# A change to a kernel

A Trainium2 kernel in Tile. Each change is traced through the code before it is run; then its result is given, and at the end why.

## The inputs

From the reference program:

~~~python
kernel_name = 'mk_adj_preln_d2_adj_64_8a1050'
~~~

The reference program's inputs, by name, type and shape:

~~~text
x: float32 [4096, 64]
adj: float32 [4096, 4096]
L0_gnn_weight: float32 [64, 64]
L0_gnn_bias: float32 [64]
L1_gnn_weight: float32 [64, 64]
L1_gnn_bias: float32 [64]
~~~

## The kernel

This version passes the check below. Parts that the changes do not touch are left out, as marked.

~~~python
import math
from contextlib import ExitStack
import numpy as np
import concourse.bass as bass
import concourse.tile as tile
from concourse import mybir
from concourse.masks import make_identity, make_lower_triangular
from concourse._compat import with_exitstack
F32 = mybir.dt.float32
BF16 = mybir.dt.bfloat16
F8 = mybir.dt.float8e4
AF = mybir.ActivationFunctionType
ALU = mybir.AluOpType
AX = mybir.AxisListType
PSUM = bass.MemoryType.PSUM
P = 128
LN_EPS = 1e-5
MIN_NORM = 1e-15
DEG_MIN = 1e-8
MAX_NEIGH = 100.0
CLIP2 = 2.0 * math.atanh(float(np.float32(1.0 - 1e-5)))
HALF_CLIP2 = float(np.float32(CLIP2 / 2.0))
CLIP2 = 2.0 * HALF_CLIP2
U_MIN = 2e-4
U_SLOPE = 2.0 * (2.0 / 3.0 - 8.0 / 15.0 * U_MIN)
Y_MIN = 2.0 ** -24
B_MIN = 1e-7
LN_SHIFT = 34
LN2 = math.log(2.0)
BIG = 128.0
W_SHIFT = 26
# ... lines 32 to 34 left out
QB = 8
GRP = 16
CAND = 24
ELL = 8
EXTRA = 8
TAILW = CAND - ELL + EXTRA
SUB = 40
REST = 64
TB = 2
MAXT = 3
ROW1 = 4096.0
NH = 2
W8_SHIFT = 14
ONE = 14
LD = 3
DIG = 5
CNT0 = 288
MAX_DEG = 30
TANH_LOW = 0.09
TANH_C = [-1 / 3, 2 / 15, -17 / 315, 62 / 2835, -1382 / 155925, 21844 / 6081075]
TANH_TOP = 20.0
# ... lines 56 to 66 left out
):
    nc = tc.nc
    N, D = x.shape
    NB = N // P
    SB = 4
    SW = SB * P
    NS = NB // SB
    DA = D + 2
    x_v = x.rearrange("(b p) c -> p b c", p=P)
    out_v = out.rearrange("(b p) c -> p b c", p=P)
    const = ctx.enter_context(tc.tile_pool(name="const", bufs=1))
    maskp = ctx.enter_context(tc.tile_pool(name="mask", bufs=1))
    vp = ctx.enter_context(tc.tile_pool(name="vp", bufs=1, space=bass.MemoryType.DRAM))
    nc.scalar.preload_act_table_set("natural_log_exp_and_others")
    ident = const.tile([P, P], F32, name="ident")
    make_identity(nc, ident)
    ones = const.tile([P, P], F32, name="ones")
    nc.vector.memset(ones, 1.0)
    shp_c = const.tile([P, 1], F32, name="shp_c")
    nc.vector.memset(shp_c, 0.5 * LN_SHIFT * LN2)
    shm_c = const.tile([P, 1], F32, name="shm_c")
    nc.vector.memset(shm_c, -0.5 * LN_SHIFT * LN2)
    low_c = const.tile([P, 1], F32, name="low_c")
    nc.vector.memset(low_c, U_SLOPE * U_MIN)
    one_deg = const.tile([P, D + 3], BF16, name="one_deg")
    nc.vector.memset(one_deg, 0.0)
    nc.vector.memset(one_deg[:, D + 2 : D + 3], 1.0)
    ident_b = const.tile([P, P], BF16, name="ident_b")
    nc.vector.tensor_copy(ident_b, ident)
    w0_sb = const.tile([D, D], F32, name="w0_sb")
    nc.scalar.dma_start(out=w0_sb, in_=w0)
    w1_sb = const.tile([D, D], F32, name="w1_sb")
    nc.scalar.dma_start(out=w1_sb, in_=w1)
    b0_sb = const.tile([P, D], F32, name="b0_sb")
    nc.scalar.dma_start(out=b0_sb, in_=b0.partition_broadcast(P))
    b1_sb = const.tile([P, D], F32, name="b1_sb")
    nc.scalar.dma_start(out=b1_sb, in_=b1.partition_broadcast(P))
    def cols(t, n=D):
        return t.unsqueeze(2).to_broadcast([t.shape[0], t.shape[1], n])
    def layernorm_relu(pool, xin, h, sq):
        mean = pool.tile([P, NB], F32, name="ln_mean")
        ve = pool.tile([P, NB], F32, name="ln_ve")
        r = pool.tile([P, NB], F32, name="ln_r")
        t = pool.tile([P, NB], F32, name="ln_t")
# ... lines 111 to 123 left out
    masks = [maskp.tile([P, NB, SW], F8, name=f"mask{s}") for s in range(NS)]
    v_dram = vp.tile([N, D], F32, name="v_dram")
    with ExitStack() as l0:
        keep = l0.enter_context(tc.tile_pool(name="keep", bufs=1))
        hb = keep.tile([P, NB, DA + 1], F32, name="hb")
        lhs = keep.tile([DA, N], F32, name="lhs")
        bv = keep.tile([P, NB], F32, name="bv")
        ab = keep.tile([P, NB], F32, name="ab")
        rb = keep.tile([P, NB], F32, name="rb")
        sg = keep.tile([P, NB], F32, name="sg")
        nsg = keep.tile([P, NB], F32, name="nsg")
        kap = keep.tile([P, NB], F32, name="kap")
        with tc.tile_pool(name="prep", bufs=1) as prep, tc.tile_pool(
            name="prep_ps", bufs=2, space=PSUM
        ) as pps:
            xin = prep.tile([P, NB, D], F32, name="xin")
            nc.sync.dma_start(out=xin, in_=x_v)
            h = prep.tile([P, NB, D], F32, name="h")
            sq = prep.tile([P, NB, D], F32, name="sq")
            x2 = prep.tile([P, NB], F32, name="x2")
# ... lines 144 to 159 left out
            for g in range(NS):
                tp = pps.tile([P, SW], F32, name="tp")
# ... lines 162 to 164 left out
        adjp = l0.enter_context(tc.tile_pool(name="adjp", bufs=4))
        work = l0.enter_context(tc.tile_pool(name="work", bufs=4))
        work3 = l0.enter_context(tc.tile_pool(name="work3", bufs=3))
        work2 = l0.enter_context(tc.tile_pool(name="work2", bufs=2))
        side = l0.enter_context(tc.tile_pool(name="side", bufs=2))
        fin = l0.enter_context(tc.tile_pool(name="fin", bufs=1))
        ps_u = l0.enter_context(tc.tile_pool(name="ps_u", bufs=2, space=PSUM))
        ps_a = l0.enter_context(tc.tile_pool(name="ps_a", bufs=2, space=PSUM))
        ps_g = l0.enter_context(tc.tile_pool(name="ps_g", bufs=2, space=PSUM))
        ps_m = l0.enter_context(tc.tile_pool(name="ps_m", bufs=2, space=PSUM))
        def group(s):
            hb2 = fin.tile([P, SB, DA], F32, name="hb2")
# ... lines 177 to 180 left out
            tp = ps_m.tile([P, SW], F32, name="mi")
            for k in range(SB):
                nc.tensor.transpose(tp[0:DA, bass.ts(k, P)], hb2[:, k, :], ident)
            rhs = side.tile([DA, SW], F32, name="rhs")
            nc.scalar.copy(rhs, tp[0:DA, :])
            sp = ps_m.tile([P, SW], F32, name="mi")
            for k in range(SB):
                dg = fin.tile([P, P], F32, name="dg")
                b = s * SB + k
                nc.vector.tensor_scalar(dg, ident, sg[:, b : b + 1], None, ALU.mult)
                nc.tensor.matmul(sp[:, bass.ts(k, P)], lhsT=ones, rhs=dg, start=True, stop=True)
            sgb = side.tile([P, SW], BF16, name="sgb")
            nc.scalar.copy(sgb, sp)
            return {
                "rhs": rhs,
                "sgb": sgb,
                "g": ps_g.tile([P, SW], F32, name="g"),
            }
        def load(s, j):
            a_sb = adjp.tile([P, SB, P], F32, name="a_sb")
            nc.sync.dma_start(
                out=a_sb,
                in_=adj[bass.ts(s, SW), bass.ts(j, P)].rearrange("(b p) f -> p b f", p=P),
            )
            return a_sb
        def distance(t):
            j, gr = t["j"], t["gr"]
            u_ps = ps_u.tile([P, SW], F32, name="u_ps")
# ... lines 209 to 211 left out
            t["u"] = u = work.tile([P, SW], F32, name="u")
            t["q"] = q = work3.tile([P, SW], F32, name="q")
            t["d"] = d = work3.tile([P, SW], F32, name="d")
            t["r"] = r = work.tile([P, SW], F32, name="r")
# ... lines 216 to 222 left out
        def sum_roots(t):
            nc.gpsimd.tensor_tensor(t["u"], t["u"], t["q"], ALU.add)
        def arcsinh(t):
            nc.scalar.activation(t["u"], t["u"], AF.Ln, bias=1.0, scale=2.0)
        def clip(t):
            j, u, q = t["j"], t["u"], t["q"]
            nc.vector.tensor_scalar(
                q, t["gr"]["sgb"], nsg[:, j : j + 1], HALF_CLIP2, ALU.mult, ALU.add
            )
            nc.vector.scalar_tensor_tensor(u, u, CLIP2, q, ALU.min, ALU.max)
        def weigh_edges(t):
            nc.gpsimd.tensor_tensor(t["r"], t["u"], t["r"], ALU.mult)
            nc.gpsimd.tensor_tensor(t["r"], t["r"], t["d"], ALU.add)
        def transpose(t):
            a_ps = ps_a.tile([P, SW], BF16, name="a_ps")
            upper = t["a"].bitcast(BF16)
            for k in range(SB):
                nc.tensor.transpose(a_ps[:, bass.ts(k, P)], upper[:, k, 1 : 2 * P : 2], ident_b)
            nc.scalar.activation(masks[t["s"]][:, t["j"], :], a_ps, AF.Copy, saturate=False)
        def aggregate(t):
            s, j, r = t["s"], t["j"], t["r"]
            at = masks[s][:, j, :]
            g = t["gr"]["g"][0 : DA + 1, :]
            nc.tensor.matmul(g, lhsT=one_deg, rhs=at, start=(j == 0), stop=False)
            nc.vector.tensor_tensor(r, at, r, ALU.mult)
            nc.tensor.matmul(g, lhsT=hb[:, j, :], rhs=r, start=False, stop=(j == NB - 1))
        def finish(s, gr):
            bs = bass.ts(s, SB)
            gs = fin.tile([DA + 1, SW], F32, name="gs")
            nc.scalar.copy(gs, gr["g"][0 : DA + 1, :])
            gp = ps_m.tile([P, SW], F32, name="mi")
# ... lines 254 to 256 left out
            gc = fin.tile([P, SB, DA + 1], F32, name="gc")
            nc.vector.tensor_copy(gc, gpv)
            kd = fin.tile([P, SB], F32, name="kd")
            av = fin.tile([P, SB], F32, name="av")
            dt = fin.tile([P, SB], F32, name="dt")
            tmp = fin.tile([P, SB, D], F32, name="tmp")
# ... lines 263 to 280 left out
            tp = ps_m.tile([P, SW], F32, name="mi")
            for k in range(SB):
                nc.tensor.transpose(tp[0:D, bass.ts(k, P)], tmp[:, k, :], ident)
            at = fin.tile([DA + 1, SW], F32, name="gs")
            nc.scalar.copy(at[0:D, :], tp[0:D, :])
            tr = ps_m.tile([P, SW], F32, name="mi")
# ... lines 287 to 326 left out
    l1 = ctx.enter_context(tc.tile_pool(name="l1", bufs=1))
    x1 = l1.tile([P, NB, D], F32, name="x1")
    sup = l1.tile([P, NB, 2 * D], BF16, name="sup")
    sup3 = l1.tile([P, NB, D], BF16, name="sup3")
    tri_f = l1.tile([P, P], F32, name="tri_f")
    make_lower_triangular(nc, tri_f, val=1.0, diag=False)
    nc.vector.scalar_tensor_tensor(tri_f, ident, -BIG, tri_f, ALU.mult, ALU.add)
    before = l1.tile([P, P], BF16, name="before")
    nc.vector.tensor_copy(before, tri_f)
    rest = l1.tile([P, P], BF16, name="rest")
    nc.vector.tensor_scalar(rest, tri_f, -1.0, 1.0, ALU.mult, ALU.add)
    w_c = l1.tile([P, 1], F32, name="w_c")
    nc.vector.memset(w_c, -(BIG + W_SHIFT) * LN2)
    pair = l1.tile([P, D], F32, name="pair")
    nc.vector.tensor_tensor(pair, ident[:, 0:D], ident[:, D : 2 * D], ALU.add)
    rows = l1.tile([P, NB], mybir.dt.int32, name="rows")
    nc.gpsimd.iota(rows, pattern=[[P, NB]], base=0, channel_multiplier=1)
    with tc.tile_pool(name="mid", bufs=1) as mid, tc.tile_pool(name="mid2", bufs=2) as mid2, tc.tile_pool(
        name="mid_ps", bufs=2, space=PSUM
    ) as mps:
        nc.sync.dma_start(out=x1, in_=x_v)
        h = mid.tile([P, NB, D], F32, name="h1")
        sq = mid.tile([P, NB, D], F32, name="sq1")
        vn = mid.tile([P, NB], F32, name="vn")
        th = mid.tile([P, NB], F32, name="th")
        v_all = mid.tile([P, NB, D], F32, name="v_all")
# ... lines 353 to 369 left out
        for g in range(NS):
            bs = bass.ts(g, SB)
            tp = mps.tile([P, SW], F32, name="tp1")
            for k in range(SB):
                nc.tensor.transpose(tp[0:D, bass.ts(k, P)], h[:, g * SB + k, :], ident)
            ht = mid2.tile([D, SW], F32, name="ht")
            nc.scalar.copy(ht, tp[0:D, :])
            sp = mps.tile([P, SB, D], F32, name="sp1")
            for k in range(SB):
                nc.tensor.matmul(
                    sp[:, k, :], lhsT=ht[:, bass.ts(k, P)], rhs=w1_sb, start=True, stop=True
                )
            res = mid2.tile([P, SB, D], F32, name="res")
            nc.vector.tensor_copy(res, sp)
            parts = [sup[:, bs, 0:D], sup[:, bs, D : 2 * D], sup3[:, bs, :]]
            for n, part in enumerate(parts):
# ... lines 386 to 389 left out
    wk = ctx.enter_context(tc.tile_pool(name="wk", bufs=8))
    fk = ctx.enter_context(tc.tile_pool(name="fk", bufs=2))
    def write(s, o_ps, pool):
        bs = bass.ts(s, SB)
        ot = fk.tile([P, SW], F32, name="ot")
        nc.scalar.mul(ot, o_ps, 2.0**W_SHIFT)
        rp = pool.tile([P, SW], F32, name=f"t{s % 4}")
# ... lines 397 to 401 left out
        o_sb = fk.tile([P, SB, D], F32, name="o_sb")
        nc.vector.tensor_tensor(o_sb, rpv, x1[:, bs, :], ALU.add)
        nc.sync.dma_start(out=out_v[:, bs, :], in_=o_sb)
    for half in range(2):
        with tc.tile_pool(name=f"ps_t{half}", bufs=1, space=PSUM) as ps_t, tc.tile_pool(
            name=f"ps_o{half}", bufs=1, space=PSUM
        ) as ps_o:
            groups = range(half * 4, half * 4 + 4)
            t_ps = {s: ps_t.tile([P, SW], F32, name=f"t{s % 4}") for s in groups}
            o_ps = {s: ps_o.tile([P, SW], F32, name=f"o{s % 4}") for s in groups}
            def gather(j, ws):
                for s, w in ws.items():
                    nc.tensor.matmul(
# ... lines 415 to 425 left out
            with tc.manual_schedule():
                prev = None
                for j in reversed(range(NB)):
# ... lines 429 to 437 left out
                    if prev is not None:
                        gather(*prev)
                    ws = {}
                    for s in groups:
                        ws[s] = wk.tile([P, SW], BF16, name="w")
# ... lines 443 to 453 left out
                    prev = (j, ws)
                gather(*prev)
            for s in groups:
                write(s, o_ps[s], ps_t)
@with_exitstack
def kernel_body(
# ... lines 460 to 468 left out
):
    nc = tc.nc
    N, D = x.shape
    NB = N // P
    NQ = NB // QB
    QR = QB * P
    DT = D + 1
    JH = NB // NH
    HC = N // NH
    NG = N // GRP
    GB = P // GRP
    NSL = 2 * ELL + MAXT * TB
    SB = 4
    SW = SB * P
# ... lines 483 to 485 left out
    def nodes(v, b, n):
        h, j = divmod(b, JH)
        return v[:, h, j : j + n, :]
    dram = ctx.enter_context(tc.tile_pool(name="dram", bufs=1, space=bass.MemoryType.DRAM))
    tab_d = dram.tile([N, DT], F32, name="tab_d")
    hp_d = dram.tile([P, NB, 3 * DT], BF16, name="hp_d")
    tl_d = [dram.tile([QB, P, TAILW], F32, name=f"tl_d{q}") for q in range(NQ)]
    ta_d = [dram.tile([P, SUB], F32, name=f"ta_d{q}") for q in range(NQ)]
    flag_d = dram.tile([1, 1], I32, name="flag_d")
    tab_v = tab_d.rearrange("(p b) c -> p b c", b=NB)
    with ExitStack() as fast:
        fast.enter_context(tc.block(name="lists", schedule_with_timeline_sim=True))
        const = fast.enter_context(tc.tile_pool(name="const", bufs=1))
        maskp = fast.enter_context(tc.tile_pool(name="mask", bufs=1))
        nc.scalar.preload_act_table_set("natural_log_exp_and_others")
        ident = const.tile([P, P], F32, name="ident")
        make_identity(nc, ident)
        ident_b = const.tile([P, P], BF16, name="ident_b")
        nc.vector.tensor_copy(ident_b, ident)
        shp_c = const.tile([P, 1], F32, name="shp_c")
        nc.vector.memset(shp_c, 0.5 * LN_SHIFT * LN2)
        shm_c = const.tile([P, 1], F32, name="shm_c")
        nc.vector.memset(shm_c, -0.5 * LN_SHIFT * LN2)
        w_c = const.tile([P, 1], F32, name="w_c")
        nc.vector.memset(w_c, (W8_SHIFT + 1) * LN2)
        b0_sb = const.tile([P, D], F32, name="b0_sb")
        nc.scalar.dma_start(out=b0_sb, in_=b0.partition_broadcast(P))
        b1_sb = const.tile([P, D], F32, name="b1_sb")
        nc.scalar.dma_start(out=b1_sb, in_=b1.partition_broadcast(P))
        w0_sb = const.tile([D, D], F32, name="w0_sb")
        nc.scalar.dma_start(out=w0_sb, in_=w0)
        w1_sb = const.tile([D, D], F32, name="w1_sb")
        nc.scalar.dma_start(out=w1_sb, in_=w1)
        w1n_sb = const.tile([D, D], F32, name="w1n_sb")
        nc.vector.tensor_scalar(w1n_sb, w1_sb, -1.0, None, ALU.mult)
        tri = const.tile([P, P], BF16, name="tri")
        ones_b = const.tile([P, P], BF16, name="ones_b")
        nc.vector.memset(ones_b, 1.0)
        last = const.tile([P, P], F8W, name="last")
        part_i = const.tile([P, 1], I32, name="part_i")
        nc.gpsimd.iota(part_i, pattern=[[0, 1]], base=0, channel_multiplier=1)
        grp_i = const.tile([P, 1], I32, name="grp_i")
        nc.vector.tensor_scalar(grp_i, part_i, GB - 1, None, ALU.bitwise_and)
        grp = const.tile([P, 1], F32, name="grp")
        nc.vector.tensor_copy(grp, grp_i)
        col8_i = const.tile([P, GB], I32, name="col8_i")
        nc.gpsimd.iota(col8_i, pattern=[[1, GB]], base=0, channel_multiplier=0)
        gm = const.tile([P, GB], F32, name="gm")
        nc.vector.tensor_scalar(gm, col8_i, grp, None, ALU.is_equal)
        pw_i = const.tile([P, 1], I32, name="pw_i")
# ... lines 536 to 538 left out
        pk = const.tile([P, 2, 32], BF16, name="pk")
        nc.vector.memset(pk, 0.0)
        nc.vector.tensor_scalar(pk[:, 0, 0:GB], gm, pw_i.bitcast(F32), None, ALU.mult)
        gn = const.tile([1, CNT0 + NH * 32], BF16, name="gn")
        ones_r = const.tile([1, P], BF16, name="ones_r")
        nc.vector.memset(ones_r, 1.0)
        ones_c = const.tile([P, 1], F32, name="ones_c")
        nc.vector.memset(ones_c, 1.0)
        row_b = const.tile([P, 1], F32, name="row_b")
        nc.vector.tensor_copy(row_b, part_i)
        nc.vector.tensor_scalar(row_b, row_b, ROW1, ROW1 - NG, ALU.mult, ALU.add)
        row128 = const.tile([P, P], BF16, name="row128")
        full = const.tile([P, NQ, 6], F32, name="full")
        nc.vector.memset(full, 0.0)
        bv = const.tile([P, NB], F32, name="bv")
        kap = const.tile([P, NB], F32, name="kap")
        srb = const.tile([P, NB], F32, name="srb")
        deg = const.tile([P, NB], F32, name="deg")
        ell_v = const.tile([P, NB, ELL], F32, name="ell_v")
        ell_i = const.tile([P, NB, ELL], I32, name="ell_i")
        tail_i = const.tile([P, NB, TB], I32, name="tail_i")
        tail_r = const.tile([P, NB, TB], F32, name="tail_r")
        acc = const.tile([P, NB, D], F32, name="acc")
        def cols(t, n=D):
            return t.unsqueeze(2).to_broadcast([t.shape[0], t.shape[1], n])
        def layernorm_relu(pool, xin, h, sq):
            nb = xin.shape[1]
            mean = pool.tile([P, nb], F32, name="ln_mean")
            ve = pool.tile([P, nb], F32, name="ln_ve")
            r = pool.tile([P, nb], F32, name="ln_r")
            t = pool.tile([P, nb], F32, name="ln_t")
# ... lines 570 to 582 left out
        def tanh_over(pool, s):
            rn, n, th, p = (pool.tile(list(s.shape), F32, name=f"th_{k}") for k in "rntp")
# ... lines 585 to 607 left out
        masks = [maskp.tile([P, NB, QR], F8W, name=f"mask{q}") for q in range(NQ)]
        adjp = fast.enter_context(tc.tile_pool(name="adjp", bufs=1))
        room = adjp.tile([P, LD * HC], F32, name="room")
        lst = fast.enter_context(tc.tile_pool(name="lst", bufs=1))
        prep = fast.enter_context(tc.tile_pool(name="prep", bufs=2))
# ... lines 613 to 623 left out
        f_i = late2[:, NG : NG + 32].bitcast(I32)
        nc.gpsimd.iota(f_i, pattern=[[1, 32]], base=0, channel_multiplier=0)
        pf_i = late2[:, NG + 32 : NG + 33].bitcast(I32)
        pf = late2[:, NG + 33 : NG + 34]
        nc.vector.tensor_scalar(pf_i, part_i, 31, None, ALU.bitwise_and)
        nc.vector.tensor_copy(pf, pf_i)
        pd_i = late2[:, NG + 34 : NG + 35].bitcast(I32)
        nc.vector.tensor_scalar(pd_i, part_i, 5, None, ALU.logical_shift_right)
        nc.vector.tensor_scalar(pd_i, pd_i, DIG, 127 + ONE, ALU.mult, ALU.add)
        nc.vector.tensor_scalar(pd_i, pd_i, 23, None, ALU.logical_shift_left)
        f_e = late2[:, NG + 64 : NG + 96]
        nc.vector.tensor_scalar(f_e, f_i, pf, None, ALU.is_equal)
        nc.vector.tensor_scalar(pk[:, 1, :], f_e, pd_i.bitcast(F32), None, ALU.mult)
        row_i = late2[:, 2 * NG : 2 * NG + P].bitcast(I32)
        nc.gpsimd.iota(row_i, pattern=[[1, P]], base=1, channel_multiplier=0)
        nc.vector.tensor_copy(row128, row_i)
        tri_f = late2[:, 2 * NG + P : 2 * NG + 2 * P]
        make_lower_triangular(nc, tri_f, val=1.0, diag=True)
        nc.vector.tensor_copy(tri, tri_f)
        nc.vector.tensor_scalar(
            last,
            ident[:, P - 1 : P].to_broadcast([P, P]),
            2.0 ** (W8_SHIFT + 1),
            None,
            ALU.mult,
            saturate=False,
        )
        late = masks[NQ - 1].bitcast(F32).rearrange("p b c -> p (b c)")
        def part(at, n):
            return late[:, at : at + NB * n].rearrange("p (b c) -> p b c", c=n)
        xin = part(0, D)
        tab = part(NB * D, DT)
        sq = part(NB * (D + DT), D)
        halves = [slice(n * JH, (n + 1) * JH) for n in range(NH)]
        for n, bs in enumerate(halves):
            nc.sync.dma_start(out=xin[:, bs], in_=x_v[:, n])
        for bs in halves:
            h, sqh = tab[:, bs, 1:DT], sq[:, bs]
            x2, ab, sg = (prep.tile([P, JH], F32, name=n) for n in ("x2", "ab", "sg"))
            layernorm_relu(prep, xin[:, bs], h, sqh)
            nc.scalar.activation(sqh, h, AF.Square)
            nc.vector.tensor_reduce(x2, sqh, AX.X, ALU.add)
            nc.vector.tensor_scalar(bv[:, bs], x2, -1.0, 1.0, ALU.mult, ALU.add)
            nc.vector.tensor_scalar(ab, bv[:, bs], -1.0, None, ALU.mult)
            nc.vector.scalar_tensor_tensor(ab, bv[:, bs], B_MIN, ab, ALU.max, ALU.max)
            nc.vector.reciprocal(ab, ab)
            nc.vector.tensor_scalar(sg, bv[:, bs], 0.0, 2.0, ALU.is_ge, ALU.mult)
            nc.vector.scalar_tensor_tensor(srb[:, bs], sg, -1.0, ab, ALU.add, ALU.mult)
            nc.vector.tensor_copy(tab[:, bs, 0], srb[:, bs])
            nc.gpsimd.dma_start(out=tab_v[:, bs], in_=tab[:, bs])
        def expanded():
            nc.vector.tensor_scalar(kap, bv, MIN_NORM, 0.5, ALU.max, ALU.mult)
            hp = masks[NQ - 2].bitcast(BF16).rearrange("p b c -> p (b c)")[:, 0 : NB * 3 * DT]
            hp = hp.rearrange("p (b n c) -> p b n c", n=3, c=DT)
            for n in range(3):
                nc.vector.tensor_copy(hp[:, :, n, :], tab)
                if n < 2:
                    nc.vector.tensor_tensor(tab, tab, hp[:, :, n, :], ALU.subtract)
            nc.sync.dma_start(out=hp_d, in_=hp.rearrange("p b n c -> p b (n c)"))
        def start_out():
            nc.scalar.copy(acc, b1_sb.unsqueeze(1).to_broadcast([P, NB, D]))
        gp = fast.enter_context(tc.tile_pool(name="gp", bufs=2))
        blk = fast.enter_context(tc.tile_pool(name="blk", bufs=1))
        blk2 = fast.enter_context(tc.tile_pool(name="blk2", bufs=2))
        yp = fast.enter_context(tc.tile_pool(name="yp", bufs=3))
        mid = fast.enter_context(tc.tile_pool(name="mid", bufs=1))
        ps_a = fast.enter_context(tc.tile_pool(name="ps_a", bufs=2, space=PSUM))
        ps_w = fast.enter_context(tc.tile_pool(name="ps_w", bufs=2, space=PSUM))
        ps_t = fast.enter_context(tc.tile_pool(name="ps_t", bufs=1, space=PSUM))
        ps_o = fast.enter_context(tc.tile_pool(name="ps_o", bufs=1, space=PSUM))
        ps_s = fast.enter_context(tc.tile_pool(name="ps_s", bufs=1, space=PSUM))
        ps_m = fast.enter_context(tc.tile_pool(name="ps_m", bufs=1, space=PSUM))
        EARLY = {"middle":30,"search":30,"fetch_words":30,"tail_rows":30,"differ":30,"weigh":30,"total":30,"total_tail":30,"ell_lists":30,"tail_split":20,"tail_first":20,"tail_second":20,"gather":30,"fetch":30}
        st = {}
        groups = [(0, 8), (8, 8), (16, 8), (24, 6), (30, 2)]
        sums = [(0, 16, (0, 1)), (16, 7, (2,)), (23, 6, (3,)), (29, 3, (4,))]
        def bf(at, n):
            return room[:, at : at + n // 2].bitcast(BF16)
        W3 = 3 * D
        sup, o = [], 0
        for c, (_, nb, _) in enumerate(sums):
            n = nb + (c == len(sums) - 1)
            sup.append(bf(o, n * W3).rearrange("p (b c) -> p b c", c=W3))
            o += n * W3 // 2
        hx = []
        for _ in range(2):
            hx.append((room[:, o : o + QB * DT], room[:, o + QB * DT : o + QB * DT + SW]))
            o += QB * DT + SW
        ht_w = room[0:D, o : o + SW + P]
        o += SW + P
        ht_first = room[0:D, o : o + P]
        ones_f = room[D : D + 1, o : o + P]
        ht_shift = room[0:D, o + P : o + 2 * P + 1]
        assert o + 2 * P < LD * HC
        def load(rb, h, n):
            k = (NH * rb + h) % LD
            a_sb = room[:, k * HC : (k + 1) * HC]
            if n == 0:
                for m in range(2):
                    nc.sync.dma_start(
                        out=a_sb[:, bass.ts(m, HC // 2)],
                        in_=adj_v[rb // JH, rb % JH, :, h * HC + m * HC // 2 : h * HC + (m + 1) * HC // 2],
                    )
            a_ps = ps_a.tile([P, QB, P], BF16, name="a_ps")
            upper = a_sb.bitcast(BF16)
            for k in range(QB):
                e = 2 * (QB * n + k) + 1
                nc.tensor.transpose(a_ps[:, k, :], upper[:, e : 2 * HC : 2 * JH], ident_b)
            q, b = divmod(rb, QB)
            j0 = h * JH + n * QB
            nc.scalar.activation(
                masks[q][:, j0 : j0 + QB, bass.ts(b, P)],
                a_ps,
                AF.Copy,
                scale=2.0**-ONE,
                saturate=False,
            )
        def pack(rb, h, n):
            q, b = divmod(rb, QB)
            if h == 0 and n == 0:
                st["words", rb] = ps_w.tile([P, SW], F32, name="words")
                nc.tensor.matmul(
                    st["words", rb][:, 0 : CNT0 + 32 * NH],
                    lhsT=ones_r,
                    rhs=gn,
                    start=True,
                    stop=True,
                )
            words = st["words", rb]
            for j in range(h * JH + n * QB, h * JH + n * QB + QB):
                w = words[:, j * GB : j * GB + 32]
                w = bass.AP(
                    w.tensor, w.offset, [w.ap[0], [CNT0 + 32 * h - j * GB, 2], [1, 32]]
                )
                nc.tensor.matmul(
                    w,
                    lhsT=masks[q][:, j, bass.ts(b, P)],
                    rhs=pk,
                    start=False,
                    stop=True,
                    skip_group_check=True,
                )
        def fetch_words(rb):
            st["wsb", rb] = lst.tile([P, NG], F32, name="wsb")
            nc.scalar.copy(st["wsb", rb], st["words", rb][:, 0:NG])
            if rb % 2 == 0:
                st["cn", rb // 2] = lst.tile([P, 2, NH * 32], F32, name="cn")
            nc.scalar.copy(
                st["cn", rb // 2][:, rb % 2, :], st["words", rb][:, CNT0 : CNT0 + 32 * NH]
            )
        def counts(rb):
            cn = st["cn", rb // 2].bitcast(I32).rearrange("p r (h f) -> p (r h) f", h=NH)
            dg = lst.tile([P, 2 * NH, P // 32, 32], I32, name="dg")
            for d in range(P // 32):
# ... lines 778 to 780 left out
            db = st["db", rb // 2] = lst.tile([P, 2 * NH, P], BF16, name="db")
# ... lines 782 to 788 left out
        def seeds(rb):
            q, b = divmod(rb, QB)
            db = st["db", rb // 2]
            rp = ps_t.tile([P, NH, 2, P], BF16, name="t")
            for r in range(2):
                for h in range(NH):
                    nc.tensor.transpose(rp[:, h, r, :], db[:, r * NH + h, :], ident_b)
            rt = lst.tile([P, NH, 2 * P], BF16, name="rt")
            nc.scalar.copy(rt, rp.rearrange("p h r i -> p h (r i)"))
            t = ps_t.tile([P, NH, 2 * P], F32, name="t")
# ... lines 799 to 806 left out
        def search(rb):
            q, b = divmod(rb, QB)
            if b == 0:
                st["cand", q] = lst.tile([P, QB, CAND], F32, name="cand")
            src = st["wsb", rb]
            for r in range(CAND // 8):
                top = st["cand", q][:, b, r * 8 : r * 8 + 8]
                nc.vector.max(out=top, in_=src)
                if r < CAND // 8 - 1:
                    nc.vector.match_replace(
                        out=src, in_to_replace=top, in_values=src, imm_value=0.0
                    )
        def ell_lists(rb, nb):
            q, b = divmod(rb, QB)
            w = st["cand", q][:, b : b + nb, 0:ELL]
            r2 = slice(rb, rb + nb)
            ci = lst.tile([P, 4, ELL], I32, name="ci4")[:, 0:nb]
            e = lst.tile([P, 4, ELL], I32, name="e4")[:, 0:nb]
            kk = lst.tile([P, 4, ELL], F32, name="kk4")[:, 0:nb]
            t = lst.tile([P, 4, ELL], F32, name="t4")[:, 0:nb]
# ... lines 827 to 833 left out
        def tail_split(q):
            cand = st["cand", q]
            fl = full[:, q, :]
            bs = bass.ts(q, QB)
            nc.vector.tensor_reduce(fl[:, 0:1], cand[:, :, CAND - 1], AX.X, ALU.max)
            nc.vector.tensor_scalar(fl[:, 0:1], fl[:, 0:1], 1.0 / NG, None, ALU.mult)
            NC = QB * CAND
            scr = blk.tile([P, NSL, DT], F32, name="d").rearrange("p s c -> p (s c)")
# ... lines 842 to 865 left out
            ex = lst.tile([P, QB, EXTRA], F32, name="ex")
# ... lines 867 to 871 left out
            tl = lst.tile([P, QB, TAILW], F32, name="tl")
            NL = CAND - ELL
# ... lines 874 to 880 left out
        def tail_first(q):
            ti = lst.tile([P, 8 * TAILW], F32, name="tl")
# ... lines 883 to 885 left out
            ta = lst.tile([P, SUB], F32, name="ta")
# ... lines 887 to 894 left out
            tac = lst.tile([P, 4, SUB // 4], F32, name="tac")
            nc.vector.tensor_copy(tac, ta.rearrange("p (m k) -> p k m", k=4))
            nc.sync.dma_start(out=ta_d[q], in_=tac.rearrange("p k m -> p (k m)"))
        def tail_second(q):
            M = SUB // 4
            GW = P // 8
            tb_i = lst.tile([4 * QB, GW * M], F32, name="tb_i")
# ... lines 902 to 907 left out
            tb = lst.tile([4 * QB, REST], F32, name="tb")
# ... lines 909 to 916 left out
            lt = lst.tile([32, REST], F32, name="lt")
            nc.vector.transpose(lt, tb)
            lv = lt.rearrange("p (s t n b) -> p s n b t", s=2, t=TB, n=2)
            li = lst.tile([P, QB, TB], I32, name="li")
# ... lines 921 to 928 left out
        def fetch(u):
            rb = u["ell"]
            hi = blk2.tile([P, 2, DT], F32, name="hi")
            u["hi"] = hi[:, :, 1:DT]
            nc.scalar.dma_start(out=hi, in_=tab_v[:, rb : rb + 2, :])
            if u["tail"]:
                t0, nt = u["tail"]
                u["mr"] = blk.tile([P, MAXT * TB, P], F32, name="mr")
# ... lines 937 to 941 left out
        def gather(u):
            rb = u["ell"]
            g = u["g"] = gp.tile([P, NSL, DT], F32, name="g")
# ... lines 945 to 956 left out
        def tail_rows(u):
# ... lines 958 to 961 left out
            oh = u["oh"] = blk.tile([P, MAXT * TB, P], BF16, name="oh")
# ... lines 963 to 971 left out
            mp = ps_m.tile([P, MAXT * TB, P], BF16, name="mi")
# ... lines 973 to 976 left out
            sel = u["sel"] = ps_s.tile([P, MAXT * TB, DT], F32, name="sel")
# ... lines 978 to 987 left out
        def differ(u):
            g, rb, ns = u["g"], u["ell"], u["ns"]
            d = u["d"] = blk.tile([P, NSL, DT], F32, name="d")
# ... lines 991 to 996 left out
            w = u["w"] = blk.tile([P, NSL], F32, name="w")
# ... lines 998 to 1009 left out
            rj = u["rj"] = blk.tile([P, NSL], F32, name="rj")
            wn = w[:, 0:ns]
            nc.scalar.activation(rj[:, 0:ns], wn, AF.Abs)
            s1 = u["s1"] = blk.tile([P, NSL], F32, name="s1")
            s2 = u["s2"] = blk.tile([P, NSL], F32, name="s2")
# ... lines 1015 to 1019 left out
        def weigh(u, stage):
            d, ns = u["d"], u["ns"]
            if stage == 0:
                for n in ("u", "q_", "r", "dd"):
                    u[n] = blk.tile([P, NSL], F32, name=n)
# ... lines 1025 to 1041 left out
            else:
                nc.vector.scalar_tensor_tensor(uu, uu, CLIP2, s2, ALU.min, ALU.max)
                nc.vector.tensor_tensor(r, uu, r, ALU.mult)
                nc.vector.scalar_tensor_tensor(r, dd, U_SLOPE * U_MIN, r, ALU.add, ALU.add)
                nc.vector.tensor_tensor(r, r, rj, ALU.mult)
        def total(u):
            d, rb, ns, r = (u[k] for k in ("d", "ell", "ns", "r"))
            q, b = divmod(rb, QB)
            if b == 0:
                st["y", q] = yp.tile([P, QB, DT], F32, name="y")
            if ns > E2:
                t0, nt = u["tail"]
                mr = u["mr"]
                for k in range(nt * TB):
                    nc.scalar.activation(
                        mr[:, k, :], u["oh"][:, k, :], AF.Copy, scale=r[:, E2 + k : E2 + k + 1]
                    )
                ag = u["ag"] = ps_s.tile([P, MAXT * TB, DT], F32, name="sel")
                for k in range(nt * TB):
                    nc.tensor.matmul(
                        ag[:, k // TB, :], lhsT=mr[:, k, :], rhs=d[:, E2 + k, :],
                        start=(k % TB == 0), stop=(k % TB == TB - 1),
                    )
            re = r[:, 0:E2]
            nc.vector.scalar_tensor_tensor(
                re, ell_v[:, rb : rb + 2].rearrange("p b s -> p (b s)"), 0.0, re,
                ALU.is_gt, ALU.mult,
            )
            nc.vector.tensor_tensor(d[:, 0:E2], d[:, 0:E2], cols(re, DT), ALU.mult)
            sv = d[:, 0:E2].rearrange("p (b s) c -> p b s c", b=2)
            for n in (4, 2, 1):
                dst = sv[:, :, 0:n] if n > 1 else st["y", q][:, b : b + 2, :].unsqueeze(2)
                nc.vector.tensor_tensor(dst, sv[:, :, 0:n], sv[:, :, n : 2 * n], ALU.add)
        def total_tail(u):
            if u["tail"]:
                t0, nt = u["tail"]
                q, b = divmod(t0, QB)
                y = st["y", q][:, b : b + nt, :]
                nc.vector.tensor_tensor(y, y, u["ag"][:, 0:nt], ALU.add)
        def transposed(src, ht):
            n = src.shape[1]
            tp = ps_o.tile([P, SW], F32, name="o")
            for k in range(n):
                nc.tensor.transpose(tp[0:D, bass.ts(k, P)], src[:, k, :], ident)
            nc.scalar.copy(ht[:, 0 : n * P], tp[0:D, 0 : n * P])
        def middle(m, stage):
            b0, nb = groups[m]
            bs = slice(b0, b0 + nb)
            y = st["y", b0 // QB][:, b0 % QB : b0 % QB + nb, :]
            v = y[:, :, 0:D]
            hq, xq = (
                t[:, 0 : nb * D].rearrange("p (b c) -> p b c", b=nb) for t in hx[m % 2]
            )
            if stage == 0:
                if m == 0:
                    nc.vector.memset(ones_f, 1.0)
                hi = hx[m % 2][0][:, 0 : nb * DT].rearrange("p (b c) -> p b c", b=nb)
                nc.sync.dma_start(out=hi, in_=tab_v[:, bs, :])
                hi = hi[:, :, 1:DT]
                nc.sync.dma_start(out=xq, in_=nodes(x_v, b0, nb))
                kd = mid.tile([P, QB], F32, name="kd")[:, 0:nb]
                ka = mid.tile([P, QB], F32, name="ka")[:, 0:nb]
                nc.vector.tensor_scalar(kd, deg[:, bs], DEG_MIN, None, ALU.max)
                nc.vector.reciprocal(kd, kd)
                nc.vector.tensor_tensor(kd, kd, kap[:, bs], ALU.mult)
                nc.vector.tensor_tensor(ka, kd, bv[:, bs], ALU.mult)
                nc.vector.tensor_tensor(kd, kd, y[:, :, D], ALU.mult)
                nc.vector.tensor_tensor(v, v, cols(ka), ALU.mult)
                nc.vector.tensor_tensor(hi, hi, cols(kd), ALU.mult)
                nc.vector.tensor_tensor(v, v, hi, ALU.subtract)
            elif stage == 1:
                ht = hx[m % 2][0][0:D, :]
                sp = st["sp", m] = ps_t.tile([P, QB, D], F32, name="t")
                nc.tensor.matmul(
                    sp[:, 0:nb, :],
                    lhsT=ones_f,
                    rhs=b0_sb[D : D + 1].unsqueeze(1).to_broadcast([1, nb, D]),
                    start=True,
                    stop=True,
                )
                for g in range(0, nb, SB):
                    n = min(SB, nb - g)
                    transposed(v[:, g : g + n, :], ht)
                    for k in range(n):
                        nc.tensor.matmul(
                            sp[:, g + k, :], lhsT=ht[:, bass.ts(k, P)], rhs=w0_sb,
                            start=False, stop=True, skip_group_check=True,
                        )
            elif stage == 2:
                vn = mid.tile([P, QB], F32, name="vn")[:, 0:nb]
                sp = st["sp", m][:, 0:nb, :]
                nc.scalar.activation(hq, sp, AF.Square)
                nc.vector.tensor_reduce(vn, hq, AX.X, ALU.add)
                th = tanh_over(mid, vn)
                nc.vector.tensor_tensor(v, sp, cols(th), ALU.mult)
                nc.vector.tensor_tensor(xq, xq, v, ALU.add)
                layernorm_relu(mid, xq, v, hq)
                nc.vector.tensor_tensor(acc[:, bs, :], acc[:, bs, :], xq, ALU.add)
            else:
                c = [m in s[2] for s in sums].index(True)
                for g in range(0, nb, SB):
                    n = min(SB, nb - g)
                    ht = ht_w
                    transposed(v[:, g : g + n, :], ht[:, P:])
                    h, j = divmod(b0 + g, JH)
                    todo = [
                        (b0 + g + k, ht[:, bass.ts(k, P)], ht[:, bass.ts(k + 1, P)])
                        for k in range(n)
                        if j + k
                    ]
                    if j == 0:
                        nc.scalar.copy(ht_first, ht[:, P : 2 * P])
                        if h == 0:
                            nc.vector.memset(ht_shift[:, 0:1], 0.0)
                    if j + n == JH:
                        if h:
                            nc.scalar.copy(ht_shift[:, 0:1], ht_shift[:, P : P + 1])
                        nc.scalar.copy(ht_shift[:, 1:], ht[:, n * P : (n + 1) * P])
                        todo.append((b0 + g + n, ht_shift[:, 0:P], ht_first))
                        if h:
                            todo.append((NB + 1, ht_shift[:, 1:], None))
                    sp = ps_t.tile([P, 6, D], F32, name="t")
                    for k, (_, one, two) in enumerate(todo):
                        nc.tensor.matmul(
                            sp[:, k, :], lhsT=one, rhs=w1_sb, start=True, stop=two is None
                        )
                        if two is not None:
                            nc.tensor.matmul(
                                sp[:, k, :], lhsT=two, rhs=w1n_sb, start=False, stop=True
                            )
                    if b0 + g + n < NB:
                        nc.scalar.copy(ht[:, 0:P], ht[:, n * P : (n + 1) * P])
                    nt = len(todo)
                    at0 = todo[0][0] - 1 - sums[c][0]
                    dst = sup[c][:, at0 : at0 + nt, :]
                    left = sp[:, 0:nt, :]
                    res = hx[m % 2][0][:, 0 : nt * D].rearrange("p (b c) -> p b c", c=D)
                    for k in range(3):
                        part = dst[:, :, k * D : k * D + D]
                        nc.scalar.copy(part, left)
                        if k < 2:
                            nc.vector.tensor_tensor(res, left, part, ALU.subtract)
                        left = res
        def step(q, j):
            m = masks[q].bitcast(I16).rearrange("p (h j) i -> p h j i", h=NH)
            nc.vector.tensor_tensor(m[:, :, j, :], m[:, :, j, :], m[:, :, j - 1 if j else JH - 1, :], ALU.add)
        def collect(c, p, n):
# ... lines 1189 to 1191 left out
            o = ps_a.tile([P, 2, 2 * P], F32, name="a_ps")
# ... lines 1193 to 1204 left out
                    )
            ab = acc[:, p * QB + 2 * n : p * QB + 2 * n + 2, :]
            if pool:
                ev = (lst if n % 2 else blk).tile([P, 2, W3], F32, name="dg" if n % 2 else "mr")
                nc.scalar.activation(ev, o[:, :, 0:W3], AF.Copy, scale=2.0**-W8_SHIFT)
                for k in range(3):
                    nc.gpsimd.tensor_tensor(ab, ab, ev[:, :, k * D : k * D + D], ALU.add)
                return
            red = lst.tile([P, 2, D], F32, name="wsb")
            nc.vector.tensor_reduce(
                red, o[:, :, 0:W3].rearrange("p k (n c) -> p k c n", n=3), AX.X, ALU.add
            )
            a = ab.rearrange("p k c -> p (k c)")
            nc.vector.scalar_tensor_tensor(
                a, red.rearrange("p k c -> p (k c)"), 2.0**-W8_SHIFT, a, ALU.mult, ALU.add
            )
        def write(p, n):
            b = p * QB + n * SB
            nc.sync.dma_start(out=nodes(out_v, b, SB), in_=acc[:, b : b + SB, :])
        plan = []
        def at(when, fn, *args):
            plan.append((when, len(plan), fn, args))
        T0, TLOAD = 6.0, 7.0
        at(50.0, expanded)
        at(100.0, start_out)
        TLOADED = T0 + TLOAD * NB
        def loaded(rb):
            return T0 + TLOAD * (rb + 1)
        for rb in range(NB):
            for n in range(4):
                t = T0 + TLOAD * (rb + n / 4)
                at(t, load, rb, n // 2, n % 2)
                at(t + TLOAD / 4 * 1.3, pack, rb, n // 2, n % 2)
            at(loaded(rb) + 1.0, fetch_words, rb)
            at(loaded(rb) + 2.0, search, rb)
            if rb % 2:
                at(loaded(rb) + 5.5, counts, rb - 1)
                at(loaded(rb) + 8.0, seeds, rb - 1)
                nl = 2 if rb < QB else 4
                if (rb + 1) % nl == 0:
                    at(loaded(rb) + 5.0, ell_lists, rb + 1 - nl, nl)
        for q in range(NQ):
            t = loaded(q * QB + QB - 1) + 6.0
            at(t, tail_split, q)
            at(t + 12.0, tail_first, q)
            at(t + 20.0, tail_second, q)
        tails = {4: (0, 3), 5: (3, 3), 6: (6, 2)}
        for q in range(1, NQ):
            for n, (b, m) in enumerate(((0, 3), (3, 3), (6, 2))):
                tails[4 + 3 * q + n] = (q * QB + b, m)
        units = [{"ell": 2 * n, "tail": tails.get(n)} for n in range(NB // 2)]
        t = 46.0
        u_fetch = 0.0
        SH = 6.0
        ready, todo = {}, []
        for n, u in enumerate(units):
            lists = u["ell"] + 2 if u["ell"] < QB else (u["ell"] // 4 + 1) * 4
            start = max(t, loaded(lists - 1) + 6.0)
            took = 1.26 * (E2 + (u["tail"][1] * TB if u["tail"] else 0))
            t = start + took
            at(u_fetch, fetch, u)
            at(start, gather, u)
            z = start + SH
            u_fetch = z + 3.0
            at(z, tail_rows, u)
            at(z + 1.0, differ, u)
            at(z + 4.0, weigh, u, 0)
            at(z + 5.0, weigh, u, 1)
            at(z + 6.0, weigh, u, 2)
            at(z + 7.0, total, u)
            at(z + 8.0, total_tail, u)
            for k, (m, z0) in enumerate(todo):
                at(max(z, TLOADED + 4.0 + 12.0 * m) + z0, middle, m, k % 4)
            todo = []
            for m, (g0, nb) in enumerate(groups):
                if u["tail"] and m not in ready and g0 + nb <= sum(u["tail"]):
                    todo += [(m, z0) for z0 in (1.5, 4.5, 5.5, 7.5)]
                    ready[m] = t + 30.0
        for k, (m, z0) in enumerate(todo):
            at(z + 9.0 + z0, middle, m, k % 4)
        made = {}
        for p in range(NQ):
            t = loaded(p * QB + QB - 1) + 12.0
            for j in range(JH - 1):
                at(t, step, p, j)
                t += 3.0
            made[p] = t + 2.0
        pairs = sorted(
            (max([ready[m] for m in sums[c][2]] + [made[p]]), c, p)
            for c in range(len(sums))
            for p in range(NQ)
        )
        t = TLOADED
        left = {p: len(sums) for p in range(NQ)}
        for when, c, p in pairs:
            t = max(t, when)
            left[p] -= 1
            for n in range(QB // 2):
                at(t, collect, c, p, n)
                t += max(1.0, 0.2 * sums[c][1])
                if left[p] == 0 and n % 2:
                    at(t, write, p, n // 2)
        base = tc.cur_priority
        for when, _, fn, args in sorted(plan, key=lambda e: e[:2]):
            early = EARLY.get(fn.__name__, 0.0)
            tc.cur_priority = base + int(1000 * max(when - early, 0.0))
            fn(*args)
        tc.cur_priority = base + 1000000
        fm = mid.tile([P, 1], F32, name="fm")
        nc.vector.tensor_reduce(fm, full, AX.XY, ALU.max)
        nc.vector.tensor_scalar(fm, fm, 1.0, None, ALU.is_ge)
        fp = ps_m.tile([P, 1], F32, name="mi")
        nc.tensor.matmul(fp[0:1, :], lhsT=fm, rhs=ones_c, start=True, stop=True)
        fi = mid.tile([1, 1], I32, name="fi")
        nc.vector.tensor_copy(fi, fp[0:1, :])
        nc.sync.dma_start(out=flag_d, in_=fi)
    full_lists = nc.values_load(flag_d[0:1, 0:1])
    with tc.If(full_lists > 0):
        dense_path(tc, x, adj, w0, b0, w1, b1, out)
_INS = ["x", "adj", "L0_gnn_weight", "L0_gnn_bias", "L1_gnn_weight", "L1_gnn_bias"]
def kernel(**inputs):
    import concourse.bacc as _bacc
    from concourse.bass_utils import run_bass_kernel_spmd as _run
    nc = _bacc.Bacc("TRN2", target_bir_lowering=False, num_devices=1)
    arrays, args = {}, []
    for name in _INS:
        a = np.ascontiguousarray(inputs[name])
        arrays[f"in_{name}"] = a
        args.append(
            nc.dram_tensor(f"in_{name}", a.shape, mybir.dt.from_np(a.dtype), kind="ExternalInput").ap()
        )
    args.append(nc.dram_tensor("out_0", (4096, 64), F32, kind="ExternalOutput").ap())
    with tile.TileContext(nc) as tc:
        kernel_body(tc, *args)
    r = _run(nc, [arrays], core_ids=[0])
    return r.results[0]["out_0"]
~~~

## The check

Each version is built for the chip and then run in the instruction-level simulator with its race detector on. The run must end, and the outputs must be finite and agree with the reference within bounds. A version can fail by a data race, a semaphore race, a deadlock, NaN or inf, wrong values, a read of memory that it has not written, or a refusal by the build. The simulator fills memory that was never written with NaN and refuses most reads of bytes that still belong to an earlier tile. Tile gives a tile its slot at its first write; tiles of one tag take their slots in the order in which the code first writes them, while other ready work may be reordered; a deadlock over slots is found when the kernel is built.

## Change 1, to the kernel above

~~~diff
--- before.py
+++ after.py
@@ -693,7 +693,7 @@
         ps_o = fast.enter_context(tc.tile_pool(name="ps_o", bufs=1, space=PSUM))
         ps_s = fast.enter_context(tc.tile_pool(name="ps_s", bufs=1, space=PSUM))
         ps_m = fast.enter_context(tc.tile_pool(name="ps_m", bufs=1, space=PSUM))
-        EARLY = {"middle":30,"search":30,"fetch_words":30,"tail_rows":30,"differ":30,"weigh":30,"total":30,"total_tail":30,"ell_lists":30,"tail_split":20,"tail_first":20,"tail_second":20,"gather":30,"fetch":30}
+        EARLY = {"middle":30,"search":30,"fetch_words":30,"tail_rows":30,"differ":30,"weigh":30,"total":30,"total_tail":30,"ell_lists":30,"tail_split":30,"tail_first":30,"tail_second":30,"gather":30,"fetch":30}
         st = {}
         groups = [(0, 8), (8, 8), (16, 8), (24, 6), (30, 2)]
         sums = [(0, 16, (0, 1)), (16, 7, (2,)), (23, 6, (3,)), (29, 3, (4,))]
@@ -1111,7 +1111,7 @@
                 nc.vector.tensor_tensor(v, v, hi, ALU.subtract)
             elif stage == 1:
                 ht = hx[m % 2][0][0:D, :]
-                sp = st["sp", m] = ps_t.tile([P, QB, D], F32, name="t")
+                sp = st["sp", m] = ps_w.tile([P, QB, D], F32, name="words")
                 nc.tensor.matmul(
                     sp[:, 0:nb, :],
                     lhsT=ones_f,
@@ -1274,7 +1274,7 @@
             at(z + 7.0, total, u)
             at(z + 8.0, total_tail, u)
             for k, (m, z0) in enumerate(todo):
-                at(max(z, TLOADED + 4.0 + 12.0 * m) + z0, middle, m, k % 4)
+                at(max(z, TLOADED + 4.0 + 12.0 * m) + z0 - 30.0, middle, m, k % 4)
             todo = []
             for m, (g0, nb) in enumerate(groups):
                 if u["tail"] and m not in ready and g0 + nb <= sum(u["tail"]):
~~~

### Trace

1. Hunks in order.
 - `EARLY`: the three tail stages go from 20 to 30; only `tc.cur_priority` changes.
 - `middle` stage 1: `sp` moves from `ps_t` tag "t" (bufs=1) to `ps_w` tag "words" (bufs=2), shape [P, 8, 64] F32.
 - `at(max(z, TLOADED + 4.0 + 12.0 * m) + z0 - 30.0, middle, ...)`: middles 0 to 3 are planned 30 earlier. This touches `y`, `hx`, `ones_f`, `sup` and `ht_w`, the latter four inside `room`.

2. `EARLY`. The calls are made in `sorted(plan, key=lambda e: e[:2])`, by `when`; EARLY enters only the priority. Data dependences follow the order of the calls, so priority moves ready work and no reader past its writer. Closed by that sort.

3. PSUM slot of `sp`. 8*64*4 = 2048 bytes, one bank, the same as `words` [P, 512] F32. The stage's first matmul has `start=True` over columns 0:nb*64 and later ones accumulate with `start=False`; the Trainium skill says the first clears the bits of its bank and quadrants, and no other group shares this bank. Legal.

4. Can "words" deadlock? Times: `pack(rb,0,0)` at 8.275+7*rb, `fetch_words(rb)` at 14+7*rb. For m=0, max(z7, 234): unit starts run 46, 66.16, 86.32, 106.48, 126.64, 154.36, 182.08, 207.28 (E2 is not printed; 16 is taken from `2 * ELL`), so z7 = 213.28 and 234 wins. Stages fall at 205.5, 208.5, 209.5, 211.5. Words 27 is fetched at 203, words 28 is written at 204.275 and fetched at 210, sp is written at 208.5 and last read at 211.5 or before, words 29 is written at 211.275 after fetch 28. At most two are live when each is requested. No cycle shows in the printed lines.

5. Is y complete when m=0 starts? Its last tail is unit 6, z6 = 188.08, `total_tail` at 196.08, before 205.5. Closed for m=0.

6. Is y complete for m=1? It waits on unit 9, whose start is 262.72, z9 = 268.72, `total` 275.72, `total_tail` 276.72. It is planned in unit 10: start 287.92, z10 = 293.92, so stage 0 is at 293.92+1.5-30 = 265.42 and stage 3 at 271.42. All four stages are called before `total_tail(u)` of unit 9, whose `nc.vector.tensor_tensor(y, y, u["ag"][:, 0:nt], ALU.add)` adds the tail of blocks 14 and 15. Those edges are missing from the result. m=2 (346.06 against 357.36) and m=3 (401.5 against 410.28) have the same inversion. Values, finite; Tile orders what the calls say.

7. Does `room` still belong to the loads when m=0 runs? HC = 2048, three slots of 2048 floats. sup takes 1536+672+576+384 = 3168; hx[0] is 3168 to 4200, hx[1] to 5232, ht_w to 5872, ones_f from 5872 (slot 2). The old earliest time was 235.5, after the last load call at 6+7*31.75 = 228.25. Now:
 - load(29,0,0) at 209, k = 58%3 = 1, rewrites floats 2048 to 4095. `xq` (3688 onward) was filled with x at 205.5 and is read by stage 2 at 209.5, so most of it is adjacency.
 - stage 2 at 209.5 writes `hq` into 3168 to 3679; load(29,0,1) at 210.75 does no DMA and transposes that slot, so mask entries of block 29 come from squares.
 - load(29,1,0) at 212.5, k = 2, overwrites `ones_f`, whose memset runs only for m == 0. m=1 then uses adjacency as the ones row.
 - stage 3 at 211.5 writes sup[0] at the bottom of slot 0; load(30,0,0) at 216, k = 60%3 = 0, overwrites all those columns. The sup[0] blocks of m=0 are lost before any `collect`.

8. Does this appear as a race or a stale-tile read? `room` is one tile written under one name, so Tile tracks the overlaps and orders each pair in call order; every byte read was written. The contents are adjacency or ordinary floats, so NaN is not forced. Corrupt words for block 29 might spoil an index; `ell_lists` and `gather` are partly left out, so an out-of-range gather is only possible.

9. Weighing. Certain on every schedule: sup[0] overwritten by load 30, x replaced in stage 2, ones_f overwritten, tails dropped in m=1 to 3. The slots build and the values are mostly finite. A bad gather index from block 29 ranks lower. The forecast is a completed run with outputs outside the bounds.

Verdict before the run: it gives wrong values (chance of passing: 2 in 100).

### Result

The version read memory that it had not written, or went out of bounds.

~~~text
RuntimeError: Attempt to read data for sbuf tensor y_6445 (id: 452) accessed memory that's potentially conflicting with
  - y_1101 (line 1051, id: 105)
~~~

## Trying a fix

The message reports a read through y_6445 of bytes that still belong to y_1101; line 1051 and id 105 are y_1101's, id 452 is y_6445's. Tag "y" of `yp` has three slots for four values of q, so y_6445 is likely the q=3 tile in the slot of q=0. Group m=3 reads blocks 24 to 29 of q=3. With step 6's times, its stage 0 is called at 430 + 1.5 - 30 = 401.5, but unit 14 (`"ell": 28`), which first writes blocks 28 and 29, reaches `total` at 402.28 + 7 = 409.28. So `y[:, :, D]` and `v` are read there unwritten: more than the missing tails of step 6. The `- 30.0` sets it off. Calls must follow their producers again; the priority cannot repair their order, and m=0 to 2 share the line.

~~~diff
--- before.py
+++ after.py
@@ -1275,5 +1275,5 @@
             at(z + 8.0, total_tail, u)
             for k, (m, z0) in enumerate(todo):
-                at(max(z, TLOADED + 4.0 + 12.0 * m) + z0 - 30.0, middle, m, k % 4)
+                at(max(z, TLOADED + 4.0 + 12.0 * m) + z0, middle, m, k % 4)
             todo = []
             for m, (g0, nb) in enumerate(groups):
~~~

Stage 0 of m=3 returns to 431.5, after unit 14's `total` and `total_tail`; m=1 and m=2 follow their tails too. Stage 0 of m=0 returns to 235.5, after the last load call at 228.25, which protects `room`. The tail priorities and the move of `sp` to "words" stay. Words 31 is fetched at 231 and `sp` is first written at 238.5, so no slot cycle appears. The remaining risk is a race under the changed instruction order. Chance of passing: 90 in 100.

The patched version passed the check.

The pass confirms that the call order was the fault, and the patch cures it; the patched version was not run on a chip. It gives up the earlier calls of middles 0 to 3; the tail priorities and `sp` in "words" stay. On the printed times a shift below 7.25 would have kept m=0 behind the last load too, but no run tried one. No run tested either remaining hunk alone.

## Why change 1 failed

The deciding rule is in the code and the check: dependences follow call order, and most reads of bytes that still belong to an earlier tile are refused. Before the change, stage 0 of m=3 at 431.5 stood after both `total` and `total_tail` of unit 14, which protected the read. A chip would give wrong outputs (not run): stale values would enter blocks 28 and 29, and the later `total` could not reach the output stages.

The trace in hindsight. Step 6 found the inversion but compared middle only with `total_tail`, and dismissed m=3 as "the same inversion". For m=1 and m=2 that holds, because every `total` of their blocks is called earlier. For m=3 it does not, since unit 14 is the first to write the group's last two blocks.

Step 8's "every byte read was written" holds for `room`, which is all that it examined, and not for `y`. Comparing `y = st["y", b0 // QB][:, b0 % QB : b0 % QB + nb, :]` with `st["y", q][:, b : b + 2, :]` would have shown the gap, and `bufs=3` whose bytes lay there. Step 9 counted m=3 only among the dropped tails, so its forecast of a completed run was false too.

Step 7's overwrites in `room` recount correctly as a second fault, which the failing run did not report. In the patched version m=0 starts at 235.5, after the last load call at 228.25, so they are gone. The missing tail additions of step 6 are gone there too.

To carry over. When a planned consumer is moved earlier, compare its new time with every call that writes its slice, first writers as well as later additions, separately for each group. Where it shares storage with other calls, as in `room`, compare it also with every call that uses those bytes. If the moved call passes a later addition, a term is lost; if it passes a first writer, it reads unwritten bytes, which in a reused slot belong to an earlier tile.
